# A change to a kernel

A Trainium2 kernel in raw Bass. Each change is traced through the code before it is run; then its result is given, and at the end why.

## The inputs

From the reference program:

~~~python
kernel_name = 'mk_adj_preln_d4_adj_r2_645b92'
~~~

The reference program's inputs, by name, type and shape:

~~~text
x: float32 [64, 128, 128]
adj: float32 [64, 128, 128]
L0_gnn_pool_p: float32 [128]
L0_gnn_W_ih: float32 [384, 128]
L0_gnn_W_hh: float32 [384, 128]
L0_gnn_b_ih: float32 [384]
L0_gnn_b_hh: float32 [384]
L0_gnn_W0: float32 [1, 128, 128]
L1_gnn_W_ioux: float32 [256, 128]
L1_gnn_b_ioux: float32 [256]
L1_gnn_W_iouh: float32 [256, 128]
L1_gnn_b_iouh: float32 [256]
L1_gnn_W_coux: float32 [128, 128]
L1_gnn_b_coux: float32 [128]
L1_gnn_W_couh: float32 [128, 128]
L1_gnn_b_couh: float32 [128]
L2_gnn_eps: float32 [1]
L2_gnn_W1: float32 [128, 256]
L2_gnn_b1: float32 [256]
L2_gnn_W2: float32 [256, 128]
L2_gnn_b2: float32 [128]
L3_gnn_W_rel: float32 [128, 128]
L3_gnn_b_rel: float32 [128]
L3_gnn_W_root: float32 [128, 128]
L3_gnn_ln_gamma: float32 [128]
L3_gnn_ln_beta: float32 [128]
~~~

## The kernel

This version passes the check below. Parts that the changes do not touch are left out, as marked.

~~~python
from contextlib import ExitStack
import concourse.bass as bass
from concourse import mybir
F32 = mybir.dt.float32
BF16 = mybir.dt.bfloat16
ALU = mybir.AluOpType
ACT = mybir.ActivationFunctionType
AX_X = mybir.AxisListType.X
P = 128
UN = 4
BLK = 8
GB = P // BLK
PRO = 24
RING = 2 * UN
SB = 4
LAG = 3
BAND = BLK + LAG - 1
LN_EPS = 1e-5
def need(eng, sem, count):
    if isinstance(count, int) and count <= 0:
        return
    eng.wait_ge(sem, count)
def pipeline(eng, total, steps):
    last = max(lag for lag, _ in steps)
    def one(s, su, q):
        for lag, step in steps:
            if q is None:
                t = s - lag
                if 0 <= t < total:
                    step(t, t // UN, t % UN, t % RING)
            else:
                step(q * UN + (su - lag), q + (su - lag) // UN, (su - lag) % UN, (su - lag) % RING)
    for s in range(PRO):
        one(s, 0, None)
    with eng.Fori(PRO // UN // 2, total // UN // 2) as trip:
        for su in range(2 * UN):
            one(None, su, trip * 2)
    for s in range(total, total + last):
        one(s, 0, None)
def pairs(q, u):
    return q * 2 + u // 2 + 1
def at(tile, t):
    if isinstance(t, int):
        return tile[:, t, :]
    return tile[:, bass.ds(t, 1), :].rearrange("p a d -> p (a d)")
def rows(tensor, t):
    if isinstance(t, int):
        return tensor[t, :, :]
    return tensor[bass.ds(t, 1), :, :].rearrange("a n m -> n (a m)")
def graph_layers(nc, d, out):
    x, adj = d["x"], d["adj"]
    T, N, D = x.shape
    NBLK = N // BLK
    NG = T // GB
    assert N == P and D == P and T * BLK == 512
    at_scr = nc.dram_tensor("at_scr", (T, N, N), F32, kind="Internal").ap()
    an_scr = nc.dram_tensor("an_scr", (T, N, N), F32, kind="Internal").ap()
    c_scr = nc.dram_tensor("c_scr", (N * BAND, T), F32, kind="Internal").ap()
    h_scr = nc.dram_tensor("h_scr", (N, T, D), F32, kind="Internal").ap()
    with ExitStack() as ctx:
        def sb(name, shape):
            return ctx.enter_context(nc.sbuf_tensor(name, shape, F32))
        def sem(name):
            return ctx.enter_context(nc.semaphore(name))
        banks = [ctx.enter_context(nc.psum_tensor(f"bank{i}", [P, 512], F32)) for i in range(8)]
        ident = sb("ident", [P, P])
        below = sb("below", [P, P])
        iota = sb("iota", [P, P])
        mhalf = sb("mhalf", [P, 2])
        epsc = sb("epsc", [P, 2])
        early = sb("early", [P, 13 * P + UN * 2 * P])
        w_nat = early[:, 0:13 * P].rearrange("p (i k) -> p i k", k=P)
        w_t = sb("w_t", [P, 13, P])
        w1 = sb("w1", [P, 2, P])
# ... lines 75 to 89 left out
        h_t, xpb = xh[:, 0, :, :], xh[:, 1, :, :]
        far_cols = NG * NG * NG * SB * BLK
        bdiag = sb("bdiag", [P, (SB + 1) * SB // 2 * T * BLK + 3 * far_cols])
        RUN = [(SB - e) * BLK for e in range(SB)]
        bd_near, o = [], 0
        for run in RUN:
            bd_near.append(bdiag[:, o:o + T * run].rearrange("p (g b i) -> p g b i", g=NG, b=GB))
            o += T * run
        bd_far = bdiag[:, o:o + 3 * far_cols].rearrange("p (c g b i) -> p c g b i", c=3, g=GB, b=SB)
        near_cols = o
        first = sb("first", [P, 52 * T])
# ... lines 101 to 111 left out
        cnt = sb("cnt", [P, UN, 4])
        xa_s = early[:, 13 * P:13 * P + UN * 2 * P].rearrange("p (u n) -> p u n", u=UN)
        w_s = sb("w_s", [P, 2, P])
        r_s = sb("r_s", [P, P])
# ... lines 116 to 145 left out
        adjn_done = sem("adjn_ready")
        xa_ps, xa_sb = sem("xa_product"), sem("xa_copied")
        r_ps, z_ps, n_ps = sem("r_gate_sum"), sem("z_gate_sum"), sem("n_gate_sum")
        r_done, z_done, n_done = sem("r_ready"), sem("z_ready"), sem("n_ready")
# ... lines 150 to 159 left out
        def ring(w):
            return slots1[:, w % UN, 2 + w // UN, :]
        W_IH, W_HH, W_0, W_IX, W_IH1, W_CX, W_CH = 0, 3, 6, 7, 9, 11, 12
        def alone(eng):
            eng.sem_inc(s_alone, 1)
# ... lines 165 to 174 left out
        h8 = slots1[:, :, :, :]
        cnt_of = [BLK - 1 - k + (BLK if k >= BLK - LAG else 0) for k in range(BLK)]
        cf_first = [sum(cnt_of[:k]) for k in range(BLK + 1)]
        def cf(k, i):
            o = (cf_first[k] + i) * T
            return first[:, o:o + T]
        coef = early[0:T, 0:N * BAND]
        CHUNKS = N * BAND // P
        cf_turned = wide[:, 0:CHUNKS, :]
        def h32(s):
            tile = early[:, 0:GB * P] if s == 0 else xpb[:, (s - 1) * SB * BLK:s * SB * BLK, :].rearrange("p n b -> p (n b)")
            return tile.rearrange("p (g d) -> p g d", d=P)
        def wide_rows(n):
            return max(0, min(cnt_of[n % BLK], N - 1 - n) - 1)
        def mults(n):
            return sum(1 for i in range(n + 1) if wide_rows(i) > 0)
        def state_and_next(n):
            h_n = xh[:, 0, n, :]
            return bass.AP(h_n.tensor, h_n.offset, [h_n.ap[0], [(N + 1) * T, 2], [1, T]])
# ... lines 194 to 199 left out
        s_ctp, s_cts, s_cst = sem("coef_turned"), sem("coef_copied"), sem("coef_stored")
        s_near = [sem(f"near_adj{e}") for e in range(2)]
        s_far = [sem("far_adj"), sem("far_adj_last")]
        s_tp, s_ta = sem("states_turned"), sem("states_copied")
# ... lines 204 to 206 left out
        states = h_t.rearrange("p n b -> p (n b)")
        acc_banks, bank_tr, job_banks = (bAT, bSB), bXA, (bW, bO)
        JOBS = ((4, 1, 1, (0,), 1, 0), (4, 2, 1, (0,), 1, 1), (4, 3, 1, (0,), 1, 2), (4, 4, 1, (0,), 1, 3),
                (5, 1, 1, (0,), 2, 0), (5, 3, 1, (0,), 2, 1), (6, 2, 2, (0,), 2, 2), (7, 2, 2, (0,), 2, 3),
# ... lines 211 to 213 left out
        FAR_SLOT = {(0, 1): 0, (0, 2): 1, (1, 2): 2, (0, 3): 0, (1, 3): 1, (2, 3): 2}
        def even_rows(count):
            return ((0, count),) if count % GB == 0 else ((0, count // GB * GB), (count // GB * GB, count))
        def far_width(window):
            return min(SB * BLK, N - (SB * window + 1) * BLK)
        def near_last(e):
            return min(SB * (e // SB) + SB, NBLK - 1)
        def group_nodes(e):
            return max(0, e * BLK - LAG), min(N, (e + 1) * BLK - LAG)
        def far_nodes(s):
            return max(0, s * SB * BLK - LAG), (s + 1) * SB * BLK - LAG
        taken = [0]
        slot_space = bdiag[:, :]
        def slots(width=1):
            first = taken[0]
            taken[0] += UN * width
            return slot_space[:, first * P:taken[0] * P].rearrange("p (u n) -> p u n", u=UN)
# ... lines 231 to 257 left out
        X_LOADS = (T - PRO) // UN
# ... lines 259 to 261 left out
        def _(sp):
            sp.dma_start(x_res[:, 0:PRO, :], x[0:PRO, :, :].rearrange("t n d -> n t d")).then_inc(s_xload[0], 16)
            loads = [0]
            def w(dst, src):
                sp.dma_start(dst, src).then_inc(s_wload, 16)
                loads[0] += 1
# ... lines 268 to 280 left out
            def load_rest(t, q, u, w):
                if isinstance(t, int) and PRO + t * UN < T:
                    some = slice(PRO + t * UN, PRO + (t + 1) * UN)
                    sp.dma_start(x_res[:, some, :], x[some, :, :].rearrange("t n d -> n t d")).then_inc(s_xload[1], 16)
                if isinstance(t, int) and t == PRO - 1:
                    load_late()
            def load_late():
                for dst, src in ((w1[:, :, :], d["L2_gnn_W1"].rearrange("p (c k) -> p c k", c=2)),
                                 (w2[:, :, :], d["L2_gnn_W2"].rearrange("(c p) k -> p c k", p=P)),
                                 (wrr[:, 0, :], d["L3_gnn_W_rel"]), (wrr[:, 1, :], d["L3_gnn_W_root"]),
                                 (b2_bc[:, :], d["L2_gnn_b2"].partition_broadcast(P)),
                                 (brel_bc[:, :], d["L3_gnn_b_rel"].partition_broadcast(P)),
                                 (eps1[:, :], d["L2_gnn_eps"].partition_broadcast(P))):
                    sp.dma_start(dst, src).then_inc(s_wload3, 16)
            def load_adj(t, q, u, w):
                need(sp, at_ps, t - UN + 1)
                need(sp, sum_done, t - UN + 1)
                need(sp, adjn_done, t - UN + 1)
                src = rows(adj, t)
                sp.dma_start(adj_s[:, u, :], src).then_inc(adj_in[u], 16)
            def store_at(t, q, u, w):
                need(sp, at_sb, t + 1)
                dst = rows(at_scr, t)
                sp.dma_start(dst, pa_s[:, u, 1, :]).then_inc(at_out[u], 16)
            def store_adjn(t, q, u, w):
                need(sp, adjn_done, t + 1)
                dst = rows(an_scr, t)
                sp.dma_start(dst, an_s[:, u, :]).then_inc(s_anout[u], 16)
# ... lines 309 to 314 left out
            def load_near(e):
                if e % SB == 0 and e > 0:
                    sp.wait_ge(s_acc, e)
                n0, n1 = group_nodes(e)
                run = (near_last(e) - e) * BLK
                for b in range(GB):
                    src = bass.AP(an_scr.tensor, b * NG * N * N + n0 * N + (e + 1) * BLK,
                                  [[N, n1 - n0], [N * N, NG], [1, run]])
                    sp.dma_start(bd_near[e % SB][b:(n1 - n0) * GB:GB, :, b, 0:run], src).then_inc(s_near[e % 2], 16)
            def load_coef_row(m, k):
                n = m * BLK + k
                rows_ = min(cnt_of[k], N - 1 - n)
                src = bass.AP(c_scr.tensor, n * BAND * T, [[0, P], [1, rows_ * T]])
                sp.dma_start(first[:, cf_first[k] * T:(cf_first[k] + rows_) * T], src).then_inc(s_cf[k], 16)
            def store_states(e, count):
                n0, n1 = group_nodes(e)
                sp.wait_ge(s_ta, count)
                sp.dma_start(h_scr[n0:n1, :, :].rearrange("k (b g) d -> (k b) (g d)", g=NG),
                             h8[0:(n1 - n0) * GB, e % SB, :, :].rearrange("p g d -> p (g d)")).then_inc(s_hscr, 16)
            sp.wait_ge(s_cts, 17)
            sp.dma_start(c_scr[:, :].rearrange("(c p) b -> p c b", p=P), cf_turned).then_inc(s_cst, 16)
# ... lines 336 to 342 left out
            for u in range(UN):
                sp.wait_ge(at_out[u], 16 * (T // UN))
            for m in range(NBLK):
                if 0 < m < NBLK - 1:
                    load_near(m)
                for k in range(BLK):
                    n = m * BLK + k
                    if m < NBLK - 1:
                        sp.wait_ge(s_p2, mults(n))
                        if (m + 1) * BLK + k < N - 1:
                            load_coef_row(m + 1, k)
                    if k == BLK - LAG:
                        store_states(m, m + 1)
                        if m in (SB - 1, 2 * SB - 1, 3 * SB - 1):
# ... lines 357 to 361 left out
                            for p0, p1 in even_rows((n1 - n0) * SB):
                                src = bass.AP(h_scr.tensor, n0 * T * D + p0 * GB * D, [[GB * D, p1 - p0], [1, GB * D]])
                                sp.dma_start(h32(s)[p0:p1, :, :].rearrange("p g d -> p (g d)"), src).then_inc(s_h32, 16)
            store_states(NBLK, NBLK + 1)
            def load_ae(t, q, u, w):
                need(sp, q_ae, t - UN + 1)
                src = rows(at_scr, t)
                sp.dma_start(ae_in[:, u, :], src).then_inc(in_ld[u], 16)
            def load_x(t, q, u, w):
                need(sp, q_x2, t - UN + 1)
                sp.dma_start(h_in[:, u, :], h_scr[:, t, :] if isinstance(t, int) else
                             h_scr[:, bass.ds(t, 1), :].rearrange("n a d -> n (a d)")).then_inc(in_ld[u], 16)
            def load_ac(t, q, u, w):
                need(sp, q_cvp, t - UN + 1)
                src = rows(at_scr, t)
                sp.dma_start(ac_in[:, u, :], src).then_inc(ac_ld[u], 16)
            def store_out(t, q, u, w):
                need(sp, q_o, t + 1)
                dst = rows(out, t)
                sp.dma_start(dst, o_s[:, u, :]).then_inc(o_st[u], 16)
            sp.wait_ge(s_hscr, 16 * (NBLK + 1))
            sp.wait_ge(s_job_read, len(JOBS))
            sp.wait_ge(s_acc, NBLK - 1)
            pipeline(sp, T, [(0, load_x), (0, load_ae), (14, load_ac), (18, store_out)])
            for u in range(UN):
                sp.wait_ge(o_st[u], 16 * (T // UN))
        @block.gpsimd
        def _(pool):
            g = nc.gpsimd
            g.memset(mhalf[:, :], -0.5).then_inc(s_const, 1)
            g.memset(epsc[:, :], LN_EPS).then_inc(s_const, 1)
            g.memset(ident[:, :], 0.0).then_inc(s_const, 1)
            g.memset(below[:, :], 1.0).then_inc(s_const, 1)
            pool.wait_ge(s_const, 4)
            g.affine_select(out=ident[:, :], in_=ident[:, :], compare_op=ALU.not_equal, fill=1.0, base=0,
                            pattern=[[-1, P]], channel_multiplier=1).then_inc(s_const, 1)
            g.affine_select(out=below[:, :], in_=below[:, :], compare_op=ALU.is_gt, fill=0.0, base=0,
                            pattern=[[-1, P]], channel_multiplier=1).then_inc(s_const, 1)
            g.iota(iota[:, :], pattern=[[1, P]], base=0, channel_multiplier=0,
                   allow_small_or_imprecise_dtypes=True).then_inc(s_const, 1)
            g.memset(bdiag[:, 0:near_cols], 0.0).then_inc(cleared, 1)
            pool.wait_ge(s_setp, 1)
# ... lines 404 to 418 left out
            def mask_adj(t, q, u, w):
                need(pool, ht_ps, t - RING + 1)
                need(pool, adjn_done, t + 1)
                if not isinstance(t, int):
                    alone(pool)
                g.affine_select(out=ring(w), in_=an_s[:, u, :], compare_op=ALU.is_ge, fill=0.0, base=0,
                                pattern=[[-1, P]], channel_multiplier=1).then_inc(mask_done, 1)
            def one_minus_z(t, q, u, w):
                need(pool, m_done, t)
                need(pool, z_done, t + 1)
                if not isinstance(t, int):
                    alone(pool)
                g.tensor_scalar(omz_s[:, :], z_s[:, :], -1.0, 1.0, ALU.mult, ALU.add).then_inc(omz_done, 1)
            def gate_z(t, q, u, w):
                need(pool, w_ready, t + 1)
                g.tensor_tensor(zw_s[:, :], z_s[:, :], w_s[:, u % 2, :], ALU.mult).then_inc(zo_done, 1)
            pipeline(pool, T, [(8, one_minus_z), (8, gate_z), (2, rstd(mv_a, rsA0, mvA, rsA, rs_a)),
                               (11, rstd(mv_b, rsB0, mvB, rsB, rs_b, hB)), (7, mask_adj)])
            def load_far(s, window, done):
                n0, n1 = far_nodes(s)
                slot, width = FAR_SLOT[s, window], far_width(window)
                for b in range(SB):
                    for r0, r1 in even_rows(n1 - n0):
                        src = bass.AP(an_scr.tensor, b * GB * N * N + (n0 + r0) * N + (SB * window + 1) * BLK,
                                      [[N, r1 - r0], [N * N, GB], [1, width]])
                        g.dma_start(bd_far[b + r0 * SB:r1 * SB:SB, slot, :, b, 0:width], src).then_inc(done, 16)
            pool.wait_ge(cleared, 2)
# ... lines 446 to 458 left out
            def adj_eps(t, q, u, w):
                need(pool, q_agp, t - UN + 1)
                need(pool, in_ld[u], 32 * (q + 1))
                g.tensor_tensor(ae_s[:, u, :], ae_in[:, u, :], eye_eps[:, :], ALU.add).then_inc(q_ae, 1)
            def x2b(t, q, u, w):
                need(pool, q_x2, t + 1)
                if not isinstance(t, int):
                    alone(pool)
                g.tensor_tensor(at(x_res, t), x2_s[:, u, :], b2_bc[:, :], ALU.add).then_inc(q_x2b, 1)
            def r3(i):
                return rstd(mv3[:, i, :, :], q_ve[i], q_mv[i], q_rs[i], rs3[:, i, :, :])
            pipeline(pool, T, [(1, adj_eps), (1, x2b), (1, r3(0)), (11, r3(2)), (8, r3(1))])
        @block.scalar
        def _(act):
# ... lines 473 to 483 left out
            def sig_r(t, q, u, w):
                need(act, r_ps, t + 1)
                need(act, hn_done, t)
                a.activation(r_s[:, :], bR[:, 0:P], ACT.Sigmoid, bias=bias[:, 0:1]).then_inc(r_done, 1)
            def sig_z(t, q, u, w):
                need(act, z_ps, t + 1)
                need(act, zo_done, t)
                a.activation(z_s[:, :], bZ[:, 0:P], ACT.Sigmoid,
                             bias=bias[:, 1:2]).then_inc(z_done, 1)
            def tanh_n(t, q, u, w):
                need(act, pre_done, t + 1)
                need(act, m_done, t)
                a.activation(n_s[:, :], pre_s[:, :], ACT.Tanh, bias=bcol[:, 2:3]).then_inc(n_done, 1)
            def copy_at(t, q, u, w):
                need(act, at_out[u], 16 * q)
                need(act, xa_ps, t - UN + 1)
                need(act, at_ps, t + 1)
                a.activation(pa_s[:, u, 1, :], bAT[:, 0:P], ACT.Copy).then_inc(at_sb, 1)
            def relu_a(t, q, u, w):
                need(act, xa_ps, t - UN + 1)
                need(act, nmA, q * 2 + u // 2 + 1)
                a.activation(h_a[:, u, :], at(x_res, t), ACT.Relu, bias=rs_a[:, u, 2:3],
                             scale=rs_a[:, u, 1:2]).then_inc(hA, 1)
            def tanh_score(t, q, u, w):
                need(act, pick_done, t - UN + 1)
                need(act, sc_done, t + 1)
                a.activation(th[:, u, :], score[:, u, :], ACT.Tanh, scale=rpn[:, 0:1]).then_inc(th_done, 1)
            def copy_xa(t, q, u, w):
                need(act, out_ps, t - UN + 1)
                need(act, xa_ps, t + 1)
                a.activation(xa_s[:, u, :], bXA[:, 0:2 * P], ACT.Copy).then_inc(xa_sb, 1)
            def copy_wn(t, q, u, w):
                need(act, out_ps, t - 1)
                need(act, wt_ps, t + 1)
                a.activation(wn_s[:, u % 2, :], bW[:, 0:P], ACT.Copy).then_inc(wn_sb, 1)
            def relu_b(t, q, u, w):
                need(act, ht_ps, t - UN + 1)
                need(act, nmB, q * 2 + u // 2 + 1)
                a.activation(h_b[:, u, :], at(x_res, t), ACT.Relu, bias=rs_b[:, u, 2:3],
                             scale=rs_b[:, u, 1:2]).then_inc(hB, 1)
            def copy_ht(t, q, u, w):
                need(act, wt_ps, min(t + 6, T) if isinstance(t, int) else t + 6)
                need(act, ht_ps, t + 1)
                if isinstance(t, int):
                    dst = xh[:, :, :, t:t + 1]
                else:
                    alone(act)
                    dst = xh[:, :, :, bass.ds(t, 1)]
                a.activation(dst, bW[:, P:3 * P].rearrange("p (c n a) -> p c n a", c=2, a=1),
                             ACT.Copy).then_inc(ht_sb, 1)
# ... lines 534 to 547 left out
            def copy_states(e):
                n0, n1 = group_nodes(e)
                need(act, s_hscr, 16 * (e - SB + 1))
                need(act, s_acc, SB * (e // SB) if e < NBLK else 0)
                act.wait_ge(s_tp, e + 1)
                a.activation(h8[0:(n1 - n0) * GB, e % SB, :, :], bank_tr[0:(n1 - n0) * GB, :].rearrange(
                    "p (g d) -> p g d", d=P), ACT.Copy).then_inc(s_ta, 1)
            for n in range(N):
# ... lines 556 to 558 left out
                a.activation(hc[:, :], bN[:, k * T:(k + 1) * T], ACT.Tanh, bias=bias[:, 4:5]).then_inc(s_hc, 1)
                if k == BLK - LAG:
                    copy_states(m)
            copy_states(NBLK)
            def relu2(t, q, u, w):
                need(act, q_agp, t - UN + 1)
                need(act, q_nm[0], q * 2 + u // 2 + 1)
                a.activation(h2_s[:, u, :], x2_s[:, u, :], ACT.Relu, bias=rs3[:, 0, u, 2:3],
                             scale=rs3[:, 0, u, 1:2]).then_inc(q_h2, 1)
            def copy_agg(t, q, u, w):
                need(act, q_hip, (t - UN + 1) // 2 if isinstance(t, int) else 2 * q + (u // 2) - 1)
                need(act, q_agp, t + 1)
                a.activation(agg_s[:, u, :], (banks[0], banks[7])[u % 2][:, 0:P], ACT.Copy).then_inc(q_ags, 1)
            def hidden(t, q, u, w):
                if u % 2 == 0:
                    return
                need(act, q_w2p, t - UN + 1)
                need(act, q_hip, q * 2 + u // 2 + 1)
                for c in range(2):
                    a.activation(hid_s[:, u // 2, c, :], banks[1][:, 2 * c * P:2 * (c + 1) * P], ACT.Relu,
                                 bias=bcol[:, 12 + c:13 + c]).then_inc(q_his, 1)
            def relu3(t, q, u, w):
                need(act, q_x3h, t - UN + 1)
                need(act, q_n3, t - UN + 1)
                need(act, q_nm[1], q * 2 + u // 2 + 1)
                a.activation(h3_s[:, u, :], x3_s[:, u, :], ACT.Relu, bias=rs3[:, 1, u, 2:3],
                             scale=rs3[:, 1, u, 1:2]).then_inc(q_h3, 1)
            def norm_h3(t, q, u, w):
                need(act, q_n3p, t - UN + 1)
                need(act, q_nm[2], q * 2 + u // 2 + 1)
                a.activation(n3_s[:, u, :], h3_s[:, u, :], ACT.Identity, bias=rs3[:, 2, u, 2:3],
                             scale=rs3[:, 2, u, 1:2]).then_inc(q_n3, 1)
            def turn_g(t, q, u, w):
                need(act, q_cvp, t - UN + 1)
                need(act, q_n3p, t + 1)
                a.activation(g3_s[:, u, :], banks[3][:, 0:P], ACT.Identity, bias=bcol[:, 15:16],
                             scale=bcol[:, 14:15]).then_inc(q_g3, 1)
            def copy_y1(t, q, u, w):
                need(act, q_cvp, t - UN + 1)
                need(act, q_y1p, t + 1)
                a.activation(y1_s[:, u, :], banks[4 + u % 2][:, 0:P], ACT.Copy).then_inc(q_y1, 1)
# ... lines 600 to 602 left out
        def _(dve):
# ... lines 604 to 615 left out
            def spread_of(src, st, st_sem):
                def step(t, q, u, w):
                    v.bn_stats(st[:, u, :], src(t, u)).then_inc(st_sem, 1)
                return step
            def aggregate(st, mv, st_sem, mv_sem):
                def step(t, q, u, w):
                    need(dve, st_sem, t + 1)
                    if not isinstance(t, int):
                        alone(dve)
                    v.bn_aggr(mv[:, u, :], st[:, u, :]).then_inc(mv_sem, 1)
                return step
            xload = [False]
            def mean_rstd(mv, rs, rs_sem, h_sem, out_sem):
                def step(t, q, u, w):
                    if u % 2 == 0:
                        return
                    two = slice(u - 1, u + 1)
                    need(dve, h_sem, t - UN + 1)
                    need(dve, rs_sem, pairs(q, u))
                    v.scalar_tensor_tensor(out=rs[:, two, 2:3], in0=mv[:, two, 0:1], scalar=-1.0, in1=rs[:, two, 1:2],
                                           op0=ALU.mult, op1=ALU.mult).then_inc(out_sem, 1)
                return step
            def score_a(t, q, u, w):
                need(dve, hA, t + 1)
                v.scalar_tensor_tensor(out=junk[:, 0, :], in0=h_a[:, u, :], scalar=1.0, in1=p_bc[:, :], op0=ALU.mult,
                                       op1=ALU.mult, accum_out=score[:, u, :]).then_inc(sc_done, 1)
            def stats_a(t, q, u, w):
                if isinstance(t, int):
                    dve.wait_ge(s_xload[t >= PRO], 16 if t < PRO else 16 * X_LOADS)
                elif not xload[0]:
                    dve.wait_ge(s_xload[1], 16 * X_LOADS)
                spread_of(lambda t, u: at(x_res, t), st_a, stA)(t, q, u, w)
            def row_sum(t, q, u, w):
                need(dve, adj_in[u], 16 * (q + 1))
                v.tensor_reduce(dsum[:, u, 0:1], adj_s[:, u, :], AX_X, ALU.add).then_inc(sum_done, 1)
            def sum2(t, q, u, w):
                need(dve, sum_done, t + 1)
                v.tensor_scalar(dsum[:, u, 1:2], dsum[:, u, 0:1], 0.0, dsum[:, u, 0:1], ALU.is_equal,
                                ALU.add).then_inc(dv, 1)
            def sum3(t, q, u, w):
                need(dve, dv, t * 3 + 1)
                v.reciprocal(dsum[:, u, 2:3], dsum[:, u, 1:2]).then_inc(dv, 1)
            def sum4(t, q, u, w):
                need(dve, dv, t * 3 + 2)
                v.tensor_scalar(dsum[:, u, 3:4], dsum[:, u, 0:1], 0.0, dsum[:, u, 2:3], ALU.not_equal,
                                ALU.mult).then_inc(dv, 1)
            def rank1(t, q, u, w):
                need(dve, sb_ps, t + 1)
                v.tensor_scalar(junk[:, 1, :], bSB[:, 0:P], score[:, u, :], 0.0, ALU.is_gt, ALU.add,
                                accum_out=cnt[:, u, 0:1])
            def rank1b(t, q, u, w):
                v.scalar_tensor_tensor(out=junk[:, 2, :], in0=bSB[:, 0:P], scalar=score[:, u, :], in1=below[:, :],
                                       op0=ALU.is_equal, op1=ALU.mult, accum_out=cnt[:, u, 1:2]).then_inc(rk, 1)
            def scale_adj(t, q, u, w):
                need(dve, s_anout[u], 16 * q)
                need(dve, mask_done, t - UN + 1)
                v.tensor_tensor(an_s[:, u, :], adj_s[:, u, :], bSB[:, P:2 * P], ALU.mult).then_inc(adjn_done, 1)
            def rank2(t, q, u, w):
                need(dve, rk, t * 2 + 1)
                v.tensor_tensor(cnt[:, u, 2:3], cnt[:, u, 0:1], cnt[:, u, 1:2], ALU.add).then_inc(rk, 1)
            def rank3(t, q, u, w):
                need(dve, xa_ps, t - UN + 1)
                need(dve, th_done, t + 1)
                need(dve, rk, t * 2 + 2)
                v.tensor_scalar(pa_s[:, u, 0, :], iota[:, :], cnt[:, u, 2:3], th[:, u, :], ALU.is_equal,
                                ALU.mult).then_inc(pick_done, 1)
            def gate_n(t, q, u, w):
                need(dve, n_ps, t + 1)
                need(dve, r_done, t + 1)
                v.scalar_tensor_tensor(out=hn_s[:, :], in0=bN[:, P:2 * P],
                                       scalar=bcol[:, 5:6], in1=r_s[:, :],
                                       op0=ALU.add, op1=ALU.mult).then_inc(hn_done, 1)
            def gate_n2(t, q, u, w):
                need(dve, hn_done, t + 1)
                v.tensor_tensor(pre_s[:, :], hn_s[:, :], bN[:, 0:P],
                                ALU.add).then_inc(pre_done, 1)
            def new_w(t, q, u, w):
                need(dve, omz_done, t + 1)
                need(dve, n_done, t + 1)
                v.tensor_tensor(m_s[:, :], omz_s[:, :], n_s[:, :], ALU.mult).then_inc(m_done, 1)
            def new_w2(t, q, u, w):
                need(dve, zo_done, t + 1)
                need(dve, wt_ps, t - 1)
                need(dve, m_done, t + 1)
                v.tensor_tensor(w_s[:, (u + 1) % 2, :], m_s[:, :], zw_s[:, :], ALU.add).then_inc(w_ready, 1)
            def x1(t, q, u, w):
                need(dve, out_ps, t + 1)
                v.tensor_tensor(at(x_res, t), at(x_res, t), bO[:, 0:P], ALU.add).then_inc(x1_done, 1)
            def stats_b(t, q, u, w):
                need(dve, x1_done, t + 1)
                if not isinstance(t, int):
                    alone(dve)
                spread_of(lambda t, u: at(x_res, t), st_b, stB)(t, q, u, w)
            pipeline(dve, T, [(8, gate_n), (4, sum2), (8, gate_n2), (5, rank1), (5, rank1b), (8, new_w),
                              (3, mean_rstd(mv_a, rs_a, rsA, hA, nmA)), (4, sum3),
                              (12, mean_rstd(mv_b, rs_b, rsB, hB, nmB)), (8, new_w2),
                              (5, scale_adj), (5, rank2), (10, x1), (1, stats_a), (4, sum4), (5, rank3),
                              (10, stats_b), (1, aggregate(st_a, mv_a, stA, mvA)), (4, score_a), (3, row_sum),
                              (10, aggregate(st_b, mv_b, stB, mvB))])
            dve.wait_ge(s_ctp, 1)
            v.tensor_copy(cf_turned[:, 0:8, :], bAT[:, :].rearrange("p (c b) -> p c b", b=T))
            v.tensor_copy(cf_turned[:, 8:CHUNKS, :], bSB[:, 0:(CHUNKS - 8) * T].rearrange("p (c b) -> p c b", b=T)).then_inc(
                s_cts, 1)
            adds, added = [0], [0]
            def add_rows(to, rows_, done, count):
                n1 = to + rows_.shape[1]
                need(dve, done, count[0])
                v.tensor_tensor(xpb[:, to:n1, :], xpb[:, to:n1, :], rows_, ALU.add).then_inc(done, 1)
                count[0] += 1
            def add_wide(n):
                dve.wait_ge(s_p2, mults(n))
                if n % BLK in (0, 1, BLK - 1):
                    need(dve, s_acc_read, added[0])
                tile = p2_far if n % BLK == BLK - 2 else p2
                add_rows(n + 2, tile[:, 0:wide_rows(n), :], s_wide, adds)
            def add_near(m, first_row, last_row):
                if first_row == 0:
                    dve.wait_ge(s_acc, m)
                need(dve, s_wide, adds[0])
                add_rows(m * BLK + first_row, acc_banks[m % 2][:, first_row * T:(last_row + 1) * T].rearrange(
                    "p (i b) -> p i b", b=T), s_acc_read, added)
            for n in range(N):
                m, k = n // BLK, n % BLK
                x_n = xpb[:, n, :]
                dve.wait_ge(s_r2, n + 1)
                need(dve, s_h, n)
                v.tensor_tensor(rx[:, :], rg[:, :], x_n, ALU.mult).then_inc(s_rx, 1)
                if n > 0 and wide_rows(n - 1):
                    add_wide(n - 1)
                dve.wait_ge(s_z2, n + 1)
                v.tensor_tensor(zx, zg[:, :], x_n, ALU.mult).then_inc(s_zx, 1)
                if k == BLK - 1 and n < N - 1:
                    add_near(m + 1, 0, 1)
                if n < N - 1:
                    dve.wait_ge(s_cf[k], 16 * (m + 1))
                    dve.wait_ge(s_omz, n + 1)
                    dve.wait_ge(s_zx, n + 1)
                    v.tensor_tensor(terms[:, 2:4, :], first[:, cf_first[k] * T:(cf_first[k] + 1) * T].rearrange(
                        "p (a b) -> p a b", a=1).to_broadcast([P, 2, T]), terms[:, 0:2, :], ALU.mult).then_inc(s_cc, 1)
                    dve.wait_ge(s_cc, n + 1)
                    need(dve, s_wide, adds[0])
                    need(dve, s_acc_read, added[0])
                    v.tensor_tensor(xp_a, xpb[:, n + 1, :], c_zx, ALU.add).then_inc(s_xa, 1)
                    dve.wait_ge(s_hc, n + 1)
                    v.tensor_tensor(p1, c_omz, hc[:, :], ALU.mult).then_inc(s_p1, 1)
                    v.tensor_tensor(t1, omz, hc[:, :], ALU.mult).then_inc(s_t1, 1)
                    dve.wait_ge(s_xa, n + 1)
                    dve.wait_ge(s_p1, n + 1)
                    dve.wait_ge(s_t1, n + 1)
                    v.tensor_tensor(state_and_next(n), terms[:, 1:5:3, :], fresh[:, :, :], ALU.add).then_inc(s_h, 1)
                else:
                    dve.wait_ge(s_omz, n + 1)
                    dve.wait_ge(s_hc, n + 1)
                    v.tensor_tensor(t1, omz, hc[:, :], ALU.mult).then_inc(s_t1, 1)
                    dve.wait_ge(s_zx, n + 1)
                    dve.wait_ge(s_t1, n + 1)
                    v.tensor_tensor(h_t[:, n, :], t1, zx, ALU.add).then_inc(s_h, 1)
                if wide_rows(n):
                    more = wide_rows(n)
                    dve.wait_ge(s_h, n + 1)
                    need(dve, s_wide, adds[0])
                    o = (cf_first[k] + 1) * T
                    to = p2_far if k == BLK - 2 else p2
                    v.tensor_tensor(to[:, 0:more, :], first[:, o:o + more * T].rearrange("p (i b) -> p i b", b=T),
                                    h_t[:, n:n + 1, :].to_broadcast([P, more, T]), ALU.mult).then_inc(s_p2, 1)
                if m > 0 and k == 0:
                    add_near(m, 2, 4)
                if m > 0 and k == 1:
                    add_near(m, 5, 7)
                for item, (m0, k0, parts, sources, window, quarter) in enumerate(JOBS):
                    if (m0, k0 + parts - 1) == (m, k):
                        first_node, width = (SB * window + 1) * BLK, far_width(window)
                        dst = xpb[:, first_node:first_node + width, quarter:T:SB]
                        dve.wait_ge(s_job, item + 1)
                        need(dve, s_job_read, item)
                        v.tensor_tensor(dst, dst, job_banks[item % 2][:, 0:width * GB].rearrange("p (n b) -> p n b", b=GB),
                                        ALU.add).then_inc(s_job_read, 1)
            dve.wait_ge(s_wload3, 16 * NW3)
            v.tensor_scalar(eps1[:, :], eps1[:, :], 1.0, None, ALU.add).then_inc(s_setp, 1)
            dve.wait_ge(s_setp, 4)
            v.tensor_scalar(eye_eps[:, :], ident[:, :], eps1[:, 0:1], None, ALU.mult).then_inc(s_setp, 1)
            def x2(t, q, u, w):
                need(dve, q_x2b, t - UN + 1)
                need(dve, q_h2, t - UN + 1)
                need(dve, in_ld[u], 32 * (q + 1))
                v.tensor_tensor(x2_s[:, u, :], at(x_res, t), h_in[:, u, :], ALU.add).then_inc(q_x2, 1)
            def x3(t, q, u, w):
                need(dve, q_x3h, t - UN + 1)
                need(dve, q_h3, t - UN + 1)
                need(dve, q_x2b, t + 1)
                need(dve, q_w2p, t + 1)
                v.tensor_tensor(x3_s[:, u, :], at(x_res, t), (banks[2], banks[6])[u % 2][:, 0:P],
                                ALU.add).then_inc(q_x3, 1)
            def spread3(i, src, ready):
                def step(t, q, u, w):
                    need(dve, ready, t + 1)
                    v.bn_stats(st3[:, i, u, :], src[:, u, :]).then_inc(q_st[i], 1)
                return step
            def aggregate3(i):
                return aggregate(st3[:, i, :, :], mv3[:, i, :, :], q_st[i], q_mv[i])
            def finish_a(t, q, u, w):
                need(dve, q_cvp, t + 1)
                v.tensor_tensor(cb_s[:, u, :], banks[4 + u % 2][:, P:2 * P], brel_bc[:, :], ALU.add).then_inc(q_cb, 1)
            def finish_b(t, q, u, w):
                need(dve, o_st[u], 16 * q)
                need(dve, q_x3h, t + 1)
                need(dve, q_cb, t + 1)
                v.scalar_tensor_tensor(out=o_s[:, u, :], in0=cb_s[:, u, :], scalar=0.0, in1=at(x_res, t),
                                       op0=ALU.max, op1=ALU.add).then_inc(q_o, 1)
            def x3h(t, q, u, w):
                need(dve, q_h3, t + 1)
                v.tensor_tensor(at(x_res, t), x3_s[:, u, :], h3_s[:, u, :], ALU.add).then_inc(q_x3h, 1)
            def nm3(i, h_sem):
                return mean_rstd(mv3[:, i, :, :], rs3[:, i, :, :], q_rs[i], h_sem, q_nm[i])
            pipeline(dve, T, [(1, x2), (8, x3), (11, x3h), (1, spread3(0, x2_s, q_x2)), (2, nm3(0, q_h2)), (9, nm3(1, q_h3)),
                              (12, nm3(2, q_n3)), (11, spread3(2, h3_s, q_h3)), (16, finish_a),
                              (8, spread3(1, x3_s, q_x3)), (1, aggregate3(0)), (11, aggregate3(2)), (16, finish_b),
                              (8, aggregate3(1))])
        @block.tensor
        def _(pe):
            mm, turn = nc.tensor.matmul, nc.tensor.transpose
            pe.wait_ge(s_wload, 16 * NW)
            pe.wait_ge(s_const, 7)
            for i in range(13):
                ins = turn(banks[i // 4][:, (i % 4) * P:(i % 4 + 1) * P], w_nat[:, i, :], ident[:, :])
                if i % 4 == 3:
                    ins.then_inc(s_wt_ps, 1)
            turn(banks[3][:, P:P + 16], b_nat[:, :], ident[0:16, 0:16]).then_inc(s_wt_ps, 1)
            pe.wait_ge(s_wt_sb, 5)
            def add(out_, l, r, start=False):
                return mm(out_, l, r, start=start, stop=True, skip_group_check=True)
            def turn_adj(t, q, u, w):
                need(pe, at_sb, t)
                need(pe, adj_in[u], 16 * (q + 1))
                turn(bAT[:, 0:P], adj_s[:, u, :], ident[:, :]).then_inc(at_ps, 1)
            def spread(t, q, u, w):
                need(pe, adjn_done, t)
                need(pe, sc_done, t + 1)
                need(pe, dv, t * 3 + 3)
                turn(bSB[:, 0:P], score[:, u, :].to_broadcast([P, P]), ident[:, :])
                turn(bSB[:, P:2 * P], dsum[:, u, 3:4].to_broadcast([P, P]), ident[:, :]).then_inc(sb_ps, 1)
            def pick_rows(t, q, u, w):
                need(pe, xa_sb, t)
                need(pe, hA, t + 1)
                need(pe, at_sb, t + 1)
                need(pe, pick_done, t + 1)
                mm(bXA[:, 0:2 * P], h_a[:, u, :], pa_s[:, u, :, :].rearrange("p c n -> p (c n)"),
                   start=True, stop=True).then_inc(xa_ps, 1)
            def gru_in(t, q, u, w):
                need(pe, xa_sb, t + 1)
                for bank, done, w in ((bR, r_done, W_IH), (bZ, z_done, W_IH + 1), (bN, pre_done, W_IH + 2)):
                    need(pe, done, t)
                    add(bank[:, 0:P], w_t[:, w, :], xa_s[:, u, 0:P], True)
            def gru_state(t, q, u, w):
                need(pe, w_ready, t + 1)
                add(bR[:, 0:P], w_t[:, W_HH, :], w_s[:, u % 2, :]).then_inc(r_ps, 1)
                add(bN[:, P:2 * P], w_t[:, W_HH + 2, :], w_s[:, u % 2, :]).then_inc(n_ps, 1)
                add(bZ[:, 0:P], w_t[:, W_HH + 1, :], w_s[:, u % 2, :]).then_inc(z_ps, 1)
            def turn_w(t, q, u, w):
                need(pe, wn_sb, t)
                need(pe, ht_sb, t - 5)
                need(pe, w_ready, t + 2)
                turn(bW[:, 0:P], w_s[:, (u + 1) % 2, :], ident[:, :]).then_inc(wt_ps, 1)
            def layer0(t, q, u, w):
                need(pe, x1_done, t)
                need(pe, wn_sb, t + 1)
                mm(bO[:, 0:P], xa_s[:, u, P:2 * P], wn_s[:, u % 2, :], start=True, stop=True).then_inc(out_ps, 1)
            def turn_h(t, q, u, w):
                need(pe, ht_sb, t)
                need(pe, wn_sb, min(t + 5, T) if isinstance(t, int) else t + 5)
                need(pe, hB, t + 1)
                need(pe, mask_done, t + 1)
                turn(bW[:, P:2 * P], h_b[:, u, :], ident[:, :])
                mm(bW[:, 2 * P:3 * P], h_b[:, u, :], ring(w), start=True, stop=True).then_inc(ht_ps, 1)
            def coef_turns(t, q, u, w):
                if isinstance(t, int) and t == T - 1:
                    pe.wait_ge(s_cts, 16)
                    pe.wait_ge(adjn_done, T)
                    pe.wait_ge(at_sb, T)
                    pe.wait_ge(pick_done, T)
                    for c in range(CHUNKS):
                        bank = (bAT, bSB)[c // 8]
                        ins = turn(bank[:, c % 8 * T:(c % 8 + 1) * T], coef[:, c * P:(c + 1) * P], ident[0:T, 0:T])
                    ins.then_inc(s_ctp, 1)
            pipeline(pe, T, [(8, gru_state), (10, layer0), (6, pick_rows), (5, spread), (14, turn_h), (9, turn_w),
                             (3, turn_adj), (7, gru_in), (13, coef_turns)])
            def own(bank, w, m, j):
                n0 = m * BLK + 2 * j
                add(bank[:, 2 * j * T:(2 * j + 2) * T], w_t[:, w, :], h_t[:, n0:n0 + 2, :].rearrange("p n b -> p (n b)"),
                    j == 0)
            def turn_group(e):
                n0, n1 = group_nodes(e)
                pe.wait_ge(s_h, n1)
                need(pe, s_ta, e)
                for gg in range(NG):
                    ins = turn(bank_tr[0:(n1 - n0) * GB, gg * P:(gg + 1) * P], states[:, n0 * T + gg:n1 * T:NG],
                               ident[:, :])
                ins.then_inc(s_tp, 1)
            def near(e, target, groups):
                n0, n1 = group_nodes(e)
                kk = (n1 - n0) * GB
                cols = slice((target - e - 1) * BLK, (target - e) * BLK)
                for gg in groups:
                    opens = e == (target - 1) // SB * SB and gg == 0
                    if opens:
                        need(pe, s_acc_read, 3 * (target - 2))
                    if opens and target < 3:
                        pe.wait_ge(s_cts, 17)
                    ins = add(acc_banks[target % 2][:, :].rearrange("p (i b g) -> p g b i", g=NG, i=BLK)[:, gg, :, :],
                              h8[0:kk, e % SB, gg, :], bd_near[e % SB][0:kk, gg, :, cols], opens)
                return ins
            def far(m, k):
                for item, (m0, k0, parts, sources, window, quarter) in enumerate(JOBS):
                    if m == m0 and k0 <= k < k0 + parts:
                        width = far_width(window)
                        products = [(s, i) for s in sources for i in range(SB)]
                        part = k - k0
                        if part == 0:
                            need(pe, s_job_read, item - 1)
                            pe.wait_ge(s_far[0], 16 * SB * (8 if window == 3 else 5))
                            if 2 in sources:
                                pe.wait_ge(s_far[1], 16 * SB)
                            pe.wait_ge(s_h32, 16 * (max(sources) + 2))
                        for s, i in products[part * len(products) // parts:(part + 1) * len(products) // parts]:
                            n0, n1 = far_nodes(s)
                            kk = (n1 - n0) * SB
                            ins = add(job_banks[item % 2][:, 0:width * GB].rearrange(
                                "p (n b i) -> p i b n", b=SB, i=SB)[:, i, :, :], h32(s)[0:kk, quarter + SB * i, :],
                                bd_far[0:kk, FAR_SLOT[s, window], quarter + SB * i, :, 0:width],
                                (s, i) == products[0])
                        if part == parts - 1:
                            ins.then_inc(s_job, 1)
            pe.wait_ge(ht_sb, T)
            pe.wait_ge(x1_done, T)
            pe.wait_ge(z_done, T)
            pe.wait_ge(pre_done, T)
            own(bR, W_IX, 0, 0)
            own(bZ, W_IX + 1, 0, 0)
            add(bR[:, 0:T], w_t[:, W_IH1, :], xpb[:, 0, :]).then_inc(s_r2p, 1)
            add(bZ[:, 0:T], w_t[:, W_IH1 + 1, :], xpb[:, 0, :]).then_inc(s_z2p, 1)
            for n in range(N):
                m, k = n // BLK, n % BLK
                goes_on = m < NBLK - 1
                if k < BLK // 2:
                    need(pe, s_hc, n)
                    own(bN, W_CX, m, k)
                if k == BLK - LAG:
                    turn_group(m)
                if k == BLK - 2 and goes_on:
                    pe.wait_ge(s_ta, m + 1)
                    pe.wait_ge(s_near[m % 2], 16 * GB * (m // 2 + 1))
                    near(m, m + 1, (0, 1))
                pe.wait_ge(s_rx, n + 1)
                add(bN[:, k * T:(k + 1) * T], w_t[:, W_CH, :], rx[:, :]).then_inc(s_c2p, 1)
                if n == N - 1:
                    break
                if k == BLK - 1:
                    own(bR, W_IX, m + 1, 0)
                elif k in (0, 2, 4):
                    own(bR, W_IX, m, k // 2 + 1)
                if 1 <= k < BLK - LAG and goes_on:
                    early = [(e, gg) for e in range(m - m % SB, m) for gg in range(NG)]
                    for e, gg in early[3 * (k - 1):3 * k]:
                        near(e, m + 1, (gg,))
                far(m, k)
                if k == BLK - 2 and goes_on:
                    near(m, m + 1, (2, 3)).then_inc(s_acc, 1)
                nxt = n + 1
                col = nxt % BLK * T
                r_col, z_col = bR[:, col:col + T], bZ[:, col:col + T]
                if k in (1, 3, 5, 7):
                    pe.wait_ge(s_omz, n + 1)
                    own(bZ, W_IX + 1, *((m, k // 2 + 1) if k < BLK - 1 else (m + 1, 0)))
                pe.wait_ge(s_xa, nxt)
                add(r_col, w_t[:, W_IH1, :], xp_a)
                pe.wait_ge(s_p1, nxt)
                add(r_col, w_t[:, W_IH1, :], p1).then_inc(s_r2p, 1)
                pe.wait_ge(s_h, nxt)
                add(z_col, w_t[:, W_IH1 + 1, :], xpb[:, nxt, :]).then_inc(s_z2p, 1)
            turn_group(NBLK)
            pe.wait_ge(s_ta, NBLK + 1)
            pe.wait_ge(s_hc, N)
            pe.wait_ge(s_wload3, 16 * NW3)
            def aggregate(t, q, u, w):
                need(pe, q_ags, t - 1)
                need(pe, q_h2, t + 1)
                need(pe, q_ae, t + 1)
                mm((banks[0], banks[7])[u % 2][:, 0:P], h2_s[:, u, :], ae_s[:, u, :], start=True,
                   stop=True).then_inc(q_agp, 1)
            def mlp_in(t, q, u, w):
                if u % 2 == 0:
                    return
                need(pe, q_his, t - 1)
                need(pe, q_ags, t + 1)
                two = agg_s[:, u - 1:u + 1, :].rearrange("p a n -> p (a n)")
                mm(banks[1][:, 0:2 * P], w1[:, 0, :], two, start=True, stop=True)
                mm(banks[1][:, 2 * P:4 * P], w1[:, 1, :], two, start=True, stop=True).then_inc(q_hip, 1)
            def mlp_out(t, q, u, w):
                need(pe, q_x3, t - 1)
                need(pe, q_his, 4 * q + 2 * (u // 2) + 2)
                bank = (banks[2], banks[6])[u % 2]
                col = slice((u % 2) * P, (u % 2 + 1) * P)
                mm(bank[:, 0:P], hid_s[:, u // 2, 0, col], w2[:, 0, :], start=True, stop=False)
                mm(bank[:, 0:P], hid_s[:, u // 2, 1, col], w2[:, 1, :], start=False, stop=True).then_inc(q_w2p, 1)
            def turn_n3(t, q, u, w):
                need(pe, q_g3, t)
                need(pe, q_n3, t + 1)
                turn(banks[3][:, 0:P], n3_s[:, u, :], ident[:, :]).then_inc(q_n3p, 1)
            def rel_root(t, q, u, w):
                need(pe, q_cb, t - 1)
                need(pe, q_g3, t + 1)
                add(banks[4 + u % 2][:, 0:2 * P], g3_s[:, u, :], wrr[:, :, :].rearrange("p c n -> p (c n)"),
                    True).then_inc(q_y1p, 1)
            def conv(t, q, u, w):
                need(pe, q_y1, t + 1)
                need(pe, ac_ld[u], 16 * (q + 1))
                add(banks[4 + u % 2][:, P:2 * P], ac_in[:, u, :], y1_s[:, u, :]).then_inc(q_cvp, 1)
            pipeline(pe, T, [(5, mlp_in), (8, mlp_out), (4, aggregate), (15, rel_root), (14, turn_n3), (16, conv)])
_INS = ['x', 'adj', 'L0_gnn_pool_p', 'L0_gnn_W_ih', 'L0_gnn_W_hh', 'L0_gnn_b_ih', 'L0_gnn_b_hh', 'L0_gnn_W0',
        'L1_gnn_W_ioux', 'L1_gnn_b_ioux', 'L1_gnn_W_iouh', 'L1_gnn_b_iouh', 'L1_gnn_W_coux', 'L1_gnn_b_coux',
        'L1_gnn_W_couh', 'L1_gnn_b_couh', 'L2_gnn_eps', 'L2_gnn_W1', 'L2_gnn_b1', 'L2_gnn_W2', 'L2_gnn_b2',
        'L3_gnn_W_rel', 'L3_gnn_b_rel', 'L3_gnn_W_root', 'L3_gnn_ln_gamma', 'L3_gnn_ln_beta']
def kernel(**inputs):
    import numpy as _np
    import concourse.bacc as _bacc
    from concourse import mybir as _mybir
    from concourse.bass_utils import run_bass_kernel_spmd as _run
    nc = _bacc.Bacc("TRN2", target_bir_lowering=False, num_devices=1)
    arrays, dram = {}, {}
    for name in _INS:
        a = _np.ascontiguousarray(inputs[name])
        arrays[f"in_{name}_dram"] = a
        dram[name] = nc.dram_tensor(f"in_{name}_dram", a.shape, _mybir.dt.from_np(a.dtype), kind="ExternalInput").ap()
    out = nc.dram_tensor("out_0_dram", inputs["x"].shape, _mybir.dt.float32, kind="ExternalOutput").ap()
    graph_layers(nc, dram, out)
    r = _run(nc, [arrays], core_ids=[0])
    return r.results[0]["out_0_dram"]
~~~

## The check

Each version is built for the chip and then run in the instruction-level simulator with its race detector on. The run must end, and the outputs must be finite and agree with the reference within bounds. A version can fail by a data race, a semaphore race, a deadlock, NaN or inf, wrong values, a read of memory that it has not written, or a refusal by the build. The simulator fills memory that was never written with NaN and refuses most reads of bytes that still belong to an earlier tile.

## Change 1, to the kernel above

~~~diff
--- before.py
+++ after.py
@@ -897,8 +897,15 @@
                         bank = (bAT, bSB)[c // 8]
                         ins = turn(bank[:, c % 8 * T:(c % 8 + 1) * T], coef[:, c * P:(c + 1) * P], ident[0:T, 0:T])
                     ins.then_inc(s_ctp, 1)
+            def unread(count):
+                for _ in range(count):
+                    mm(bank_tr[:, 0:P], ident[:, :], below[:, :], start=True, stop=True)
+            def drain(t, q, u, w):
+                if isinstance(t, int) and t >= T - 8:
+                    pe.wait_ge(xa_sb, T)
+                    unread(4 if t >= T - 6 else 2)
             pipeline(pe, T, [(8, gru_state), (10, layer0), (6, pick_rows), (5, spread), (14, turn_h), (9, turn_w),
-                             (3, turn_adj), (7, gru_in), (13, coef_turns)])
+                             (3, turn_adj), (7, gru_in), (13, coef_turns), (14, drain)])
             def own(bank, w, m, j):
                 n0 = m * BLK + 2 * j
                 add(bank[:, 2 * j * T:(2 * j + 2) * T], w_t[:, w, :], h_t[:, n0:n0 + 2, :].rearrange("p n b -> p (n b)"),
@@ -924,12 +931,21 @@
                     ins = add(acc_banks[target % 2][:, :].rearrange("p (i b g) -> p g b i", g=NG, i=BLK)[:, gg, :, :],
                               h8[0:kk, e % SB, gg, :], bd_near[e % SB][0:kk, gg, :, cols], opens)
                 return ins
-            def far(m, k):
+            EARLY = (2, 2, 2, 2, 3, 1, 0, 0)
+            def near_early(m, k, gap):
+                todo = [(e, gg) for e in range(m - m % SB, m) for gg in range(NG)]
+                o, count = sum(EARLY[:k]), EARLY[k]
+                ahead = count // 2 if k < 4 else max(count - 1, 0)
+                todo = todo[o:o + ahead] if gap == 0 else todo[o + ahead:o + count]
+                for e, gg in todo if m < NBLK - 1 else ():
+                    near(e, m + 1, (gg,))
+                return len(todo)
+            def far(m, k, gap):
                 for item, (m0, k0, parts, sources, window, quarter) in enumerate(JOBS):
                     if m == m0 and k0 <= k < k0 + parts:
                         width = far_width(window)
                         products = [(s, i) for s in sources for i in range(SB)]
-                        part = k - k0
+                        parts, part = 2 * parts, 2 * (k - k0) + gap
                         if part == 0:
                             need(pe, s_job_read, item - 1)
                             pe.wait_ge(s_far[0], 16 * SB * (8 if window == 3 else 5))
@@ -945,6 +961,8 @@
                                 (s, i) == products[0])
                         if part == parts - 1:
                             ins.then_inc(s_job, 1)
+                        return 1
+                return 0
             pe.wait_ge(ht_sb, T)
             pe.wait_ge(x1_done, T)
             pe.wait_ge(z_done, T)
@@ -956,30 +974,39 @@
             for n in range(N):
                 m, k = n // BLK, n % BLK
                 goes_on = m < NBLK - 1
+                filled = near_early(m, k, 0) + far(m, k, 0)
                 if k < BLK // 2:
                     need(pe, s_hc, n)
                     own(bN, W_CX, m, k)
+                    filled += 1
                 if k == BLK - LAG:
                     turn_group(m)
-                if k == BLK - 2 and goes_on:
+                    filled += 2
+                if k == BLK - 2:
                     pe.wait_ge(s_ta, m + 1)
-                    pe.wait_ge(s_near[m % 2], 16 * GB * (m // 2 + 1))
-                    near(m, m + 1, (0, 1))
+                    if goes_on:
+                        pe.wait_ge(s_near[m % 2], 16 * GB * (m // 2 + 1))
+                        near(m, m + 1, (0, 1))
+                        filled += 2
+                unread(2 - filled)
                 pe.wait_ge(s_rx, n + 1)
                 add(bN[:, k * T:(k + 1) * T], w_t[:, W_CH, :], rx[:, :]).then_inc(s_c2p, 1)
                 if n == N - 1:
                     break
+                filled = near_early(m, k, 1) + far(m, k, 1)
                 if k == BLK - 1:
                     own(bR, W_IX, m + 1, 0)
+                    filled += 2
                 elif k in (0, 2, 4):
                     own(bR, W_IX, m, k // 2 + 1)
-                if 1 <= k < BLK - LAG and goes_on:
-                    early = [(e, gg) for e in range(m - m % SB, m) for gg in range(NG)]
-                    for e, gg in early[3 * (k - 1):3 * k]:
-                        near(e, m + 1, (gg,))
-                far(m, k)
+                    filled += 1
+                else:
+                    filled += 1
                 if k == BLK - 2 and goes_on:
                     near(m, m + 1, (2, 3)).then_inc(s_acc, 1)
+                    filled += 2
+                if k != BLK - LAG:
+                    unread(2 - filled if n > 0 else 10)
                 nxt = n + 1
                 col = nxt % BLK * T
                 r_col, z_col = bR[:, col:col + T], bZ[:, col:col + T]
~~~

### Trace

1. Hunks in order.
 - Hunk 1 adds `unread(count)`, which writes `bank_tr[:, 0:P]` (bXA) from `ident` and `below`, and `drain`, added to the PE pipeline at lag 14.
 - Hunk 2 adds `EARLY` and `near_early`, which moves products into the acc banks bAT/bSB. `far` gains `gap`, and its `parts` are doubled (banks bW/bO).
 - Hunk 3 makes `far` return 1 after a matching job, else 0.
 - Hunk 4 reshapes the node loop: two filling places per node, `s_ta` awaited at k = 6 also for m = 15, and `unread` calls.

2. Operands of `unread`. `ident` and `below` are fp32 [128,128] in SBUF, and the output is 128 fp32 columns of one bank, legal for TensorE. Who writes `below`? The Pool memset is the fourth `s_const` increment and its affine_select the sixth. PE opens with `pe.wait_ge(s_const, 7)`, and the seven increments are four memsets, two selects and the iota. So both operands are complete. No printed line rewrites them. Some allocation lines are left out and could alias `below`; none printed does.

3. `drain` by hand. T = 64 since `T * BLK == 512`. Prologue t is below 24, so `t >= T - 8` is false; loop t is not an int. In the tail s = 64..77, drain gives t = 56..63 at s = 70..77. The maximum lag was already 14 (`turn_h`), so the tail length is unchanged.

4. Can `pe.wait_ge(xa_sb, T)` at s = 70 block for ever? The last `copy_xa` (t = 63) needs `xa_ps` 64, from `pick_rows(63)` at s = 69, and `out_ps` 60, from `layer0(59)` at s = 69. Both are queued earlier. `gru_in(63)`, just before drain in s = 70, already waits for `xa_sb` 64. That closes the hang.

5. Does drain hit a reader of bXA? The printed phase-one reader is `copy_xa`, whose 64 completions are awaited. `coef_turns` at s = 76 writes bAT and bSB, which are other banks. The start flag clears written-bits in bXA only, and no accumulation there spans it.

6. `unread` against `copy_states`, the ScalarE reader of bank_tr. At k = 5, `turn_group(m)` writes it and `filled += 2` follows, so `unread(2 - filled)` has a count of zero or less. The second gap is skipped by `if k != BLK - LAG`. At k = 6, `pe.wait_ge(s_ta, m + 1)` precedes `unread`, and `s_ta` is incremented by the copy itself. From then until k = 5 of the next block no copy is pending. The bank is free in every printed gap.

7. Last block, m = 15. At n = 126 the wait is `s_ta` 16. `copy_states(15)` follows the tanh of n = 125, whose `s_c2p` is already queued; it needs `s_hscr` 192 (stores 0 to 11), `s_acc` 12 and `s_tp` 16. All come from earlier work, so there is no cycle. At n = 127 `near_early` and `far` return nothing (if no hidden job sits there), two unread products are written, then comes break, `turn_group(16)` with `s_ta` 16 satisfied. PE matmuls start and complete in program order (the Trainium skill, TensorE page), so the turned states land last.

8. First node: k = 0 gives filled = 1, hence one product. The second count parses as `(2 - filled) if n > 0 else 10`, so ten. No pending reader, by step 5.

9. `near_early` slices. EARLY sums to 12 = 3 sources × 4 groups.
 - k = 0: ahead = 1, so gap 0 takes item 0 and gap 1 item 1. k = 3 takes items 6 and 7.
 - k = 4: o = 8, ahead = 2, so items 8 and 9, then 10.
 - k = 5: ahead = 0, so gap 1 takes item 11.
 - For m = 1 the list has four items, gone by k = 1; for m = 3 all twelve are used; for m = 4 none exist.
 Every item is issued once, and item 0 opens the bank. For m = 15 the loop runs over `()`, but the length still counts; only unread products are fewer.

10. Is k = 0 too early to open the acc bank? Target m + 1 uses parity (m+1) % 2, last read for target m − 1. The opening waits `s_acc_read` 3*(target-2) = 3*(m−1). DVE makes three reads per target: rows 0..1 at k = 7 of the block before, 2..4 at k = 0, 5..7 at k = 1. For m = 2 the wait is 3, reached at k = 1 of block 1. Reads still under way at k = 0 and 1 of block m are of bank m % 2, a different one. Target 2 also waits `s_cts` 17 at m = 1, which covers the coefficient copies out of bAT.

11. Are the sources ready and preserved? For e < m, `s_ta` e+1 and the `s_near` load were awaited at k = 6 of block e. At k = 5, `copy_states(m)` writes slot m % 4, never a source slot of the same group of four. The next reuse waits on `s_acc`, incremented at k = 6 gap 1, after item 11. That ordering survives the move.

12. `far` with doubled parts. (4,1,1) makes 2 parts over 4 products: i = 0,1 then 2,3. (6,2,2) makes 4 parts of one product each. The last slice from (parts−1)*len//parts to len is never empty, so `ins` is bound; opening is keyed to `products[0]`. `s_job` rises once, at gap 1 of the last k, matching DVE's `s_job` wait at `k0 + parts - 1`, which uses the undoubled value.

13. Could waiting in gap 0 hang? Item 2 at (4,3) needs `s_job_read` 1, item 0 read at the end of DVE iteration (4,1). That iteration needs only PE work of earlier nodes. `s_h32` for source 0 comes from the loads behind the stores at m = 3, k = 5. The gates inside lines 357-361 and Pool's far loading are left out. For printed jobs, all reads that slot reuse might need belong to previous iterations.

14. Does `return 1` drop an overlapping job? The printed jobs occupy (4,1),(4,2),(4,3),(4,4),(5,1),(5,3),(6,2..3),(7,2..3), none shared. Three lines of JOBS are left out, so an overlap there cannot be judged. The banks alternate by item, and `s_job_read` item−1 protects reuse of each.

15. Other order in the loop: `own(bN, ...)` retains `need(pe, s_hc, n)`; `own(bR, ...)` still precedes the additions to `r_col`; the bZ lines are unchanged. No removed line carries a wait away: the `s_near` wait is nested under `goes_on`, with the products it guards.

16. Weighing: no printed access loses its ordering. The riskiest new one is `unread` overwriting bank_tr around the ScalarE state copy, closed by `pe.wait_ge(s_ta, m + 1)` at k = 6 and the skipped gap at k = 5. What remains is the hidden JOBS rows and allocations. The forecast is that the run ends with correct outputs.

Verdict before the run: it passes the check (chance of passing: 91 in 100).

### Result

The version passed the check. It also gave the right result on a Trainium2 chip.

## Why change 1 passed

A near version failed with a data race:

~~~text
PsumBankConflict: PSUM bank conflict (core 0): DVE READ(bank3) and the earlier PE WRITE(bank3) both use PSUM bank 3, partitions 0-31, and nothing orders them: the earlier instruction is PE instruction #1219 and engine DVE is only synchronized with PE instructions through #1215.
Prior Instruction I-14172 :  PE Matmult out=[dt.float32@bank3_set+3:[[512, 128], [4, 16], [64, 8]]] in=[dt.float32@bdiag_set+4360:[[11264, 128], [16, 16], [1, 8]], dt.float32@slots1_set+1408:[[2048, 128], [1, 128]]] start_tensor_calc=False stop_tensor_calc=True tile_size=(128, 128) tile_position=(0, 0) 
[cut]
~~~

From that version to this one:

~~~diff
--- before.py
+++ after.py
@@ -936,5 +936,5 @@
                 todo = [(e, gg) for e in range(m - m % SB, m) for gg in range(NG)]
                 o, count = sum(EARLY[:k]), EARLY[k]
-                ahead = count // 2 if k < 4 else count - 1
+                ahead = count // 2 if k < 4 else max(count - 1, 0)
                 todo = todo[o:o + ahead] if gap == 0 else todo[o + ahead:o + count]
                 for e, gg in todo if m < NBLK - 1 else ():
~~~

The weakest place is the slice arithmetic of `near_early` where `EARLY` is 0, at k = 6 and 7. `max(count - 1, 0)` gives `ahead` 0 and `o` is 12, so both slices are `todo[12:12]`, empty. Every product of `near_early` is issued by k = 5, before `near(m, m + 1, (2, 3)).then_inc(s_acc, 1)` hands the bank to DVE.

With `count - 1`, `ahead` is -1 and the gap 1 slice is `todo[11:12]`. Where the list has twelve items (m = 3, 7, 11), item 11, (m - 1, 3), is issued again at k = 6 and k = 7. The k = 7 copy follows the `s_acc` increment that releases `add_near(m + 1, 0, 1)`, and nothing orders it with that read.

The message names this write. Input offset 1408 in `slots1` is 2·512 + 3·128, slot 2, group 3. Offset 4360 in `bdiag` is 3584 + 3·256 + 8, the same slot and group at the second block of columns. The DVE read is not printed; it is likely `add_near`. The repeats would also add the product extra times (not run separately).

The deciding rule is in the PSUM page and the message: two engines on one bank and quadrant need an order. `unread` is kept off pending state copies by `pe.wait_ge(s_ta, m + 1)` and the skipped gap at k = 5.

The trace in hindsight. The forecast was right. Steps 9 to 11 decided it: each early product issued once, the bank opened only after its last reads, and sources kept. Step 9 says "Every item is issued once" but runs k = 0, 3, 4 and 5 only. It never evaluates `ahead` at k = 6 and 7, where the near version broke, so the main risk was closed by a true total without naming `max(count - 1, 0)`. Steps 13 and 14 rested partly on left-out JOBS rows and load lines, and step 2 on left-out allocations; the passing run and the chip's right result settle those doubts for this version.

To carry over. When a schedule table drives slices of a work list, evaluate the slice bounds for the entries that are zero as well: a negative `ahead` can reissue the last accumulating matmul after the semaphore that hands its PSUM bank to a reader.
